# A change to a kernel

A Trainium2 kernel in raw Bass. Each change is traced through the code before it is run; then its result is given, and at the end why.

## The inputs

The reference program's inputs, by name, type and shape:

~~~text
L0_attn_hidden_states: float32 [1, 2048, 128]
L0_attn_w_attn: float32 [128, 384]
L0_attn_b_attn: float32 [384]
L0_attn_w_proj: float32 [128, 128]
L0_attn_b_proj: float32 [128]
L0_ffn_w_gate: float32 [352, 128]
L0_ffn_w_up: float32 [352, 128]
L0_ffn_w_down: float32 [128, 352]
~~~

## The kernel

This version passes the check below.

~~~python
from contextlib import ExitStack
import concourse.bass as bass
from concourse import mybir
F32 = mybir.dt.float32
BF16 = mybir.dt.bfloat16
I32 = mybir.dt.int32
ALU = mybir.AluOpType
ACT = mybir.ActivationFunctionType
AX_X = mybir.AxisListType.X
P = 128
S, D = 2048, 128
NT = S // P
NH = 16
HD = D // NH
SCALE = float(HD) ** -0.5
GQ = 512
NG = S // GQ
TPG = GQ // P
NQ = NH // 4
PARTS = 3
ROWS = PARTS * PARTS * HD
ROWS_PAD = 96
MROW = ROWS_PAD
F = 352
BLK = 16
FCH = [(0, 128), (128, 128), (256, 96)]
XW = S + 6 * P + F
NB = XW // BLK
VC = HD + 1
RING = 4
NEG = -1e30
EPS = 1e-5
LIST = P * (S // P + 1)
BELOW_TIE = 1.0 - 3 * 2.0 ** -23
EXPONENT = 0x7F800000
ROUND = 1.5 * 2.0 ** 22
LEAD_STEPS = 5
DVE_SHARE = (1, 4)
def on_vector(n):
    num, den = DVE_SHARE
    return (n + 1) * num // den != n * num // den
def plan():
    units = [(g, hq) for g in range(NG) for hq in range(NQ)]
    steps = [(u, b) for u, (g, _) in enumerate(units) for b in reversed(range(TPG * g, NT))]
    maxes = []
    for u, (g, hq) in enumerate(units):
        for a in range(TPG):
            for j in range(4):
                for c in range(g, NG):
                    work = TPG - a if c == g else TPG
                    maxes.append((("max", u, a, j, c), work))
        maxes.append((("rows", u), 0))
    step_work = [4 * min(b - TPG * units[u][0] + 1, TPG) for u, b in steps]
    unit0 = sum(w for (u, b), w in zip(steps, step_work) if u == 0)
    lead = unit0 + LEAD_STEPS * 16
    order, done, ahead = [], 0, 0
    i = 0
    while ahead < lead:
        order.append(maxes[i][0])
        ahead += maxes[i][1]
        i += 1
    late = []
    for n in range(len(steps) + 4):
        if n < len(steps):
            order.append(("st",) + steps[n])
            done += step_work[n]
            while i < len(maxes) and ahead < done + lead:
                order.append(maxes[i][0])
                ahead += maxes[i][1]
                i += 1
        if 1 <= n <= len(steps):
            order.append(("weigh",) + steps[n - 1])
        for at, item in list(late):
            if at <= n:
                order.append(item)
                late.remove((at, item))
        if 2 <= n <= len(steps) + 1:
            u, b = steps[n - 2]
            order.append(("pv", u, b))
            if b == TPG * units[u][0]:
                late.append((n + 1, ("close", u)))
                if units[u][1] == NQ - 1:
                    late.append((n + 2, ("project", units[u][0])))
    order += [item for _, item in late]
    return units, steps, order
def build(nc, x, w_attn, b_attn, w_proj, b_proj, w_gate, w_up, w_down, out):
    units, steps, order = plan()
    max_items = [o for o in order if o[0] == "max"]
    max_no = {o: n for n, o in enumerate(max_items)}
    step_no = {s: n for n, s in enumerate(steps)}
    work_items = [o for o in order if o[0] in ("max", "rows")]
    work_no = {o: n for n, o in enumerate(work_items)}
    last_max = {u: max(max_no[o] for o in max_items if o[1] == u) for u in range(len(units))}
    pair_vec = [on_vector(n) for n in range(2 * len(steps))]
    def weighed(n, vec):
        return sum(1 for v in pair_vec[:n] if v == vec)
    def parts_of(u):
        g, hq = units[u]
        return g, hq, len(range(g, NG))
    with ExitStack() as ctx:
        def sb(name, shape, dt):
            return ctx.enter_context(nc.sbuf_tensor(name, shape, dt))
        def sem(name):
            return ctx.enter_context(nc.semaphore(name))
        psum = ctx.enter_context(nc.psum_tensor("psum", [P, 8, 512], F32))
        xin = sb("xin", [P, NT, D], F32)
        xw = sb("xw", [P, XW], F32)
        ring = sb("ring", [P, 2 * RING, 2, GQ], F32)
        ring_flat = ring[:].rearrange("p a b c -> p (a b c)")
        qv = ring_flat[:, 0:XW]
        qc = ring_flat[:, XW:2 * XW]
        xqT = ring_flat[:, XW:XW + S]
        kop = sb("kop", [P, NH, S], BF16)
        qop = sb("qop", [P, 2, NH, GQ], BF16)
        fbuf = ring_flat[:, 0:6 * F].rearrange("p (s k f) -> p s k f", s=2, k=3)
        dist = sb("dist", [P, S], F32)
        invd = sb("invd", [P, S // P + 1], F32)
        vaug = sb("vaug", [P, NT, VC * NH + 32 - VC], F32)
        xnT = sb("xnT", [P, S], F32)
        att = xnT[:, 0:GQ].rearrange("p (t d) -> p t d", d=D)
        attT = xnT[:, GQ:2 * GQ]
        rz = sb("rz", [P, TPG, 4], F32)
        osb = sb("osb", [P, 2, GQ], F32)
        hT = sb("hT", [P, 2, 3, P], F32)
        wa = sb("wa", [P, 3 * D], F32)
        wp = sb("wp", [P, D], F32)
        wgT = sb("wgT", [P, F], F32)
        wuT = sb("wuT", [P, F], F32)
        wdT = sb("wdT", [P, 3, D], F32)
        bqk = sb("bqk", [P, 2], F32)
        brow = sb("brow", [1, 2 * D], F32)
        ones = sb("ones", [1, P], F32)
        identf = sb("identf", [P, P], F32)
        identb = sb("identb", [P, P], BF16)
        tri_q = sb("tri_q", [P, P], BF16)
        tri_k = sb("tri_k", [P, P], BF16)
        st1 = sb("st1", [P, 6, NT], F32)
        amax = sb("amax", [P, NB], F32)
        sc = sb("sc", [P, NB], F32)
        famax = sb("famax", [P, 2, F // BLK], F32)
        fsc = sb("fsc", [P, 2, F // BLK], F32)
        qf = osb
        qr = ring_flat[:, 2 * XW:2 * XW + 2 * GQ].rearrange("p (t n) -> p t n", t=2)
        qpart = sb("qpart", [P, 2, PARTS, GQ], BF16)
        mxp = sb("mxp", [P, 2, TPG * 4, NG], F32)
        mneg = sb("mneg", [P, 2, TPG, 4], F32)
        mres = sb("mres", [P, 2, 2, TPG, 4], F32)
        mpart = sb("mpart", [P, 2, TPG, PARTS, 4], BF16)
        mrow = sb("mrow", [4 * PARTS, 2, GQ], BF16)
        inv_dram = nc.dram_tensor("inv_dram", [P * (S // P + 1)], F32, kind="Internal").ap()
        rows_dram = nc.dram_tensor("rows_dram", [P * LIST], F32, kind="Internal").ap()
        parts_dram = nc.dram_tensor("parts_dram", [2, PARTS, P, S], BF16, kind="Internal").ap()
        x_loaded = sem("x_loaded")
        w_loaded = sem("w_loaded")
        zeroed = sem("zeroed")
        pool_seq = sem("pool_seq")
        consts_ready = sem("consts_ready")
        iota_ready = sem("iota_ready")
        inv_ready = sem("inv_ready")
        inv_stored = sem("inv_stored")
        dist_loaded = sem("dist_loaded")
        vec_seq = sem("vec_seq")
        var_ready = sem("var_ready")
        std_ready = sem("std_ready")
        xn_ready = sem("xn_ready")
        xnT_psum = sem("xnT_psum")
        xnT_ready = sem("xnT_ready")
        qkv_psum = sem("qkv_psum")
        qk_f32 = sem("qk_f32")
        part1_ready = sem("part1_ready")
        rest1_ready = sem("rest1_ready")
        part2_ready = sem("part2_ready")
        part3_ready = sem("part3_ready")
        v_ready = sem("v_ready")
        parts_stored = [sem(f"parts_stored{i}") for i in range(2)]
        kop_loaded = [sem(f"kop_loaded{c}") for c in range(NG)]
        qop_loaded = [sem(f"qop_loaded{c}") for c in range(NG)]
        ones_rows = sem("ones_rows")
        round_ready = sem("round_ready")
        wq_ready = sem("wq_ready")
        xq_ready = sem("xq_ready")
        xqT_psum = sem("xqT_psum")
        xqT_ready = sem("xqT_ready")
        wT_psum = sem("wT_psum")
        wT_ready = sem("wT_ready")
        gu_psum = sem("gu_psum")
        eg_ready = sem("eg_ready")
        gu_used = sem("gu_used")
        fround_ready = sem("fround_ready")
        hq_seq = sem("hq_seq")
        hq_ready = sem("hq_ready")
        hT_psum = sem("hT_psum")
        hT_ready = sem("hT_ready")
        down_psum = sem("down_psum")
        down_used = sem("down_used")
        act_seq = sem("act_seq")
        scores_psum = sem("scores_psum")
        max_used = sem("max_used")
        mparts_ready = sem("mparts_ready")
        mT_psum = sem("mT_psum")
        mT_ready = sem("mT_ready")
        mrow_loaded = [sem(f"mrow_loaded{i}") for i in range(2)]
        st_psum = sem("st_psum")
        exp_done = sem("exp_done")
        weighed_vec = sem("weighed_vec")
        weighed_pool = sem("weighed_pool")
        pv_done = sem("pv_done")
        o_ready = sem("o_ready")
        oT_psum = sem("oT_psum")
        att_ready = sem("att_ready")
        attT_psum = sem("attT_psum")
        attT_ready = sem("attT_ready")
        proj_psum = sem("proj_psum")
        fin_ready = sem("fin_ready")
        stored = sem("stored")
        block = ctx.enter_context(nc.Block())
        def work_bank(n):
            return 4 + n % 2
        def out_bank(u):
            return 6 + u % 2
        x_t = x[0].rearrange("(t p) d -> p t d", p=P)
        out_t = out[0].rearrange("(t p) d -> p t d", p=P)
        N_W = 10
        def load_qop(sp, g):
            cols = slice(GQ * g, GQ * (g + 1))
            if g < 2:
                sp.wait_ge(ones_rows, 1)
            sp.wait_ge(parts_stored[0], 16 * (g + 1))
            for i in range(PARTS):
                for j in range(PARTS):
                    r = HD * (PARTS * i + j)
                    sp.dma_start(qop[r:r + HD, g % 2, :, :],
                                 parts_dram[0, i, :, cols].rearrange("(h d) n -> d h n", d=HD)
                                 ).then_inc(qop_loaded[g], 16)
        def weigh(eng, ops, u, b, vec, signal):
            g = units[u][0]
            d = b - TPG * g
            n = P * min(d + 1, TPG)
            s = step_no[(u, b)]
            x0 = S - P - P * d
            for pr in range(2):
                k = 2 * s + pr
                if pair_vec[k] != vec:
                    continue
                eng.wait_ge(exp_done, k + 1)
                slot = ring[:, k % (2 * RING), :, 0:n]
                w = dist[:, x0:x0 + n].rearrange("p (o n) -> p o n", o=1).to_broadcast([P, 2, n])
                ops.tensor_tensor(slot, slot, w, ALU.mult).then_inc(signal, 1)
        @block.sync
        def _(sp):
            for c in range(NG):
                sp.dma_start(xin[:, TPG * c:TPG * (c + 1), :], x_t[:, TPG * c:TPG * (c + 1), :]).then_inc(x_loaded, 16)
            sp.dma_start(wa[:], w_attn).then_inc(w_loaded, 16)
            sp.dma_start(bqk[:], b_attn[0:2 * D].rearrange("(t p) -> p t", p=P),
                         allow_slow_non_contiguous=True).then_inc(w_loaded, 16)
            sp.dma_start(brow[:, 0:D], b_attn[2 * D:3 * D].rearrange("(a n) -> a n", a=1)).then_inc(w_loaded, 16)
            sp.dma_start(brow[:, D:2 * D], b_proj.rearrange("(a n) -> a n", a=1)).then_inc(w_loaded, 16)
            sp.wait_ge(zeroed, 1)
            for m, w in enumerate((w_gate, w_up)):
                o = S + 3 * P * m
                sp.dma_start(xw[:, o:o + 2 * P].rearrange("p (t k) -> p t k", t=2),
                             w[0:2 * P, :].rearrange("(t p) k -> p t k", p=P)).then_inc(w_loaded, 16)
                sp.dma_start(xw[0:F - 2 * P, o + 2 * P:o + 3 * P], w[2 * P:F, :]).then_inc(w_loaded, 16)
            sp.dma_start(xw[:, S + 6 * P:XW], w_down).then_inc(w_loaded, 16)
            sp.dma_start(wp[:], w_proj).then_inc(w_loaded, 16)
            sp.wait_ge(inv_ready, 1)
            sp.dma_start(inv_dram.rearrange("(p n) -> p n", p=P), invd[:]).then_inc(inv_stored, 16)
            sp.wait_ge(inv_stored, 16)
            sp.dma_start(rows_dram.rearrange("(c y) -> c y", c=P),
                         bass.AP(inv_dram.tensor, 0, [[0, P], [1, LIST]])).then_inc(inv_stored, 16)
            sp.wait_ge(inv_stored, 32)
            sp.dma_start(dist[:], bass.AP(rows_dram.tensor, P - 1, [[LIST - 1, P], [1, S]])).then_inc(dist_loaded, 16)
            for c in range(NG):
                cols = slice(GQ * c, GQ * (c + 1))
                for t in range(2):
                    n = 2 * c + t
                    sp.wait_ge(part3_ready, n + 1)
                    sp.dma_start(parts_dram[t, :, :, cols].rearrange("i p n -> p i n"),
                                 qpart[:, t]).then_inc(parts_stored[t], 16)
                sp.wait_ge(parts_stored[1], 16 * (c + 1))
                if c == 0:
                    sp.wait_ge(ones_rows, 1)
                for i in range(PARTS):
                    for j in range(PARTS):
                        r = HD * (PARTS * i + j)
                        sp.dma_start(kop[r:r + HD, :, cols],
                                     parts_dram[1, j, :, cols].rearrange("(h d) n -> d h n", d=HD)
                                     ).then_inc(kop_loaded[c], 16)
                if c == 0:
                    load_qop(sp, 0)
            sp.wait_ge(parts_stored[0], 16 * NG)
            load_qop(sp, 1)
            for o in order:
                if o[0] == "rows":
                    u = o[1]
                    g, hq, _ = parts_of(u)
                    sp.wait_ge(mT_ready, u + 1)
                    for i in range(PARTS):
                        sp.dma_start(qop[MROW + i:MROW + i + 1, g % 2, 4 * hq:4 * hq + 4, :],
                                     mrow[4 * i:4 * i + 4, u % 2, :]).then_inc(mrow_loaded[u % 2], 16)
                if o[0] == "st" and o[2] == TPG * units[o[1]][0] and units[o[1]][1] == NQ - 1:
                    g = units[o[1]][0]
                    if g + 2 < NG:
                        sp.wait_ge(st_psum, 2 * (step_no[(o[1], o[2])] + 1))
                        load_qop(sp, g + 2)
                if o[0] == "project":
                    g = o[1]
                    sp.wait_ge(fin_ready, g + 1)
                    sp.dma_start(out_t[:, TPG * g:TPG * (g + 1), :],
                                 xin[:, TPG * g:TPG * (g + 1), :]).then_inc(stored, 16)
            sp.wait_ge(stored, 16 * NG)
        @block.gpsimd
        def _(pool):
            g_ = nc.gpsimd
            g_.memset(xw[:, S:S + 6 * P], 0.0).then_inc(zeroed, 1)
            g_.memset(ones[:], 1.0).then_inc(pool_seq, 1)
            g_.memset(identf[:], 0.0).then_inc(pool_seq, 1)
            g_.memset(identb[:], 0.0).then_inc(pool_seq, 1)
            g_.memset(tri_q[:], 0.0).then_inc(pool_seq, 1)
            g_.memset(tri_k[:], 0.0).then_inc(pool_seq, 1)
            g_.memset(mxp[:].rearrange("p a b c -> p (a b c)"), NEG).then_inc(pool_seq, 1)
            pool.wait_ge(pool_seq, 6)
            for m in (identf, identb):
                g_.affine_select(out=m[:], in_=m[:], compare_op=ALU.not_equal, fill=1.0, base=0,
                                 pattern=[[-1, P]], channel_multiplier=1).then_inc(consts_ready, 1)
            g_.affine_select(out=tri_q[:], in_=tri_q[:], compare_op=ALU.is_ge, fill=NEG, base=0,
                             pattern=[[1, P]], channel_multiplier=-1).then_inc(consts_ready, 1)
            g_.affine_select(out=tri_k[:], in_=tri_k[:], compare_op=ALU.is_ge, fill=NEG, base=0,
                             pattern=[[-1, P]], channel_multiplier=1).then_inc(consts_ready, 1)
            g_.memset(vaug[:].rearrange("p a b -> p (a b)"), 1.0).then_inc(consts_ready, 1)
            g_.iota(invd[:].bitcast(I32), pattern=[[-1, S // P + 1]], base=S,
                    channel_multiplier=-(S // P + 1)).then_inc(iota_ready, 1)
            pool.wait_ge(iota_ready, 1)
            pool.wait_ge(consts_ready, 5)
            g_.memset(kop[64:P].rearrange("p a b -> p (a b)").bitcast(F32), 0.0).then_inc(pool_seq, 1)
            pool.wait_ge(pool_seq, 7)
            g_.memset(qop[64:P].rearrange("p s a b -> p (s a b)").bitcast(F32), 0.0).then_inc(pool_seq, 1)
            pool.wait_ge(pool_seq, 8)
            g_.memset(kop[MROW:MROW + PARTS].rearrange("p a b -> p (a b)").bitcast(F32),
                      1.0019378662109375).then_inc(ones_rows, 1)
            pool.wait_ge(ones_rows, 1)
            pool.wait_ge(round_ready, 1)
            w = slice(S, XW)
            wb = slice(S // BLK, NB)
            g_.tensor_tensor(qv[:, w], qv[:, w], qc[:, w], ALU.add).then_inc(pool_seq, 1)
            pool.wait_ge(pool_seq, 9)
            g_.tensor_tensor(qv[:, w], qv[:, w], qc[:, w], ALU.subtract).then_inc(pool_seq, 1)
            pool.wait_ge(pool_seq, 10)
            g_.tensor_tensor(qv[:, w].rearrange("p (a b) -> p a b", b=BLK), qv[:, w].rearrange("p (a b) -> p a b", b=BLK),
                             sc[:, wb].rearrange("p (a o) -> p a o", o=1).to_broadcast([P, NB - S // BLK, BLK]),
                             ALU.mult).then_inc(wq_ready, 1)
            for t in range(NT):
                s = t % 2
                pool.wait_ge(fround_ready, t + 1)
                g_.tensor_tensor(fbuf[:, s, 2], fbuf[:, s, 2], fbuf[:, s, 0], ALU.add).then_inc(hq_seq, 1)
                pool.wait_ge(hq_seq, 2 * t + 1)
                g_.tensor_tensor(fbuf[:, s, 2], fbuf[:, s, 2], fbuf[:, s, 0], ALU.subtract).then_inc(hq_seq, 1)
                pool.wait_ge(hq_seq, 2 * t + 2)
                g_.tensor_tensor(fbuf[:, s, 2].rearrange("p (a b) -> p a b", b=BLK),
                                 fbuf[:, s, 2].rearrange("p (a b) -> p a b", b=BLK),
                                 fsc[:, s].rearrange("p (a o) -> p a o", o=1).to_broadcast([P, F // BLK, BLK]),
                                 ALU.mult).then_inc(hq_ready, 1)
            pool.wait_ge(dist_loaded, 16)
            for o in order:
                if o[0] == "weigh":
                    weigh(pool, g_, o[1], o[2], False, weighed_pool)
        @block.scalar
        def _(act):
            a_ = nc.scalar
            act.wait_ge(var_ready, 1)
            a_.activation(st1[:, 3], st1[:, 2], ACT.Sqrt).then_inc(std_ready, 1)
            for c in range(NG):
                act.wait_ge(xnT_psum, c + 1)
                a_.activation(xnT[:, GQ * c:GQ * (c + 1)], psum[:, c, :], ACT.Identity).then_inc(xnT_ready, 1)
            act.wait_ge(w_loaded, 16 * N_W)
            for c in range(NG):
                for t in range(2):
                    n = 2 * c + t
                    act.wait_ge(qkv_psum, 3 * c + t + 1)
                    if c >= 1:
                        act.wait_ge(part3_ready, n - 1)
                    a_.activation(qf[:, t], psum[:, 4 + t, :], ACT.Identity, bias=bqk[:, t:t + 1]).then_inc(qk_f32, 1)
                    act.wait_ge(qk_f32, n + 1)
                    if c >= 1:
                        act.wait_ge(parts_stored[t], 16 * c)
                    a_.activation(qpart[:, t, 0], qf[:, t], ACT.Identity).then_inc(part1_ready, 1)
                    act.wait_ge(rest1_ready, n + 1)
                    a_.activation(qpart[:, t, 1], qr[:, t], ACT.Identity).then_inc(part2_ready, 1)
                act.wait_ge(qkv_psum, 3 * c + 3)
                act.wait_ge(consts_ready, 5)
                for a in range(TPG):
                    ins = a_.activation(
                        vaug[:, TPG * c + a, 0:VC * NH].rearrange("p (h e) -> p h e", e=VC)[:, :, 0:HD],
                        psum[:, 6, P * a:P * (a + 1)].rearrange("p (h d) -> p h d", d=HD), ACT.Identity)
                ins.then_inc(v_ready, 1)
            act.wait_ge(wT_psum, 3)
            a_.activation(wgT[:], psum[:, 7, 0:F], ACT.Identity).then_inc(wT_ready, 1)
            a_.activation(wuT[:], psum[:, 4, 0:F], ACT.Identity).then_inc(wT_ready, 1)
            for m, (_, k) in enumerate(FCH):
                ins = a_.activation(wdT[0:k, m], psum[0:k, 5, P * m:P * (m + 1)], ACT.Identity)
                ins.then_inc(wT_ready, 1)
            for c in range(NG):
                act.wait_ge(xqT_psum, c + 1)
                a_.activation(xqT[:, GQ * c:GQ * (c + 1)], psum[:, c, :], ACT.Identity).then_inc(xqT_ready, 1)
            for t in range(NT + 1):
                if t < NT:
                    act.wait_ge(gu_psum, t + 1)
                    if t >= 2:
                        act.wait_ge(hq_ready, t - 1)
                    a_.activation(fbuf[:, t % 2, 0], psum[:, 2 * (t % 2), 0:F], ACT.Sigmoid).then_inc(eg_ready, 1)
                if t >= 1:
                    q = t - 1
                    act.wait_ge(hT_psum, q + 1)
                    if q >= 2:
                        act.wait_ge(down_psum, q - 1)
                    for m, (_, k) in enumerate(FCH):
                        ins = a_.activation(hT[0:k, q % 2, m], psum[0:k, 4 + q % 2, P * m:P * (m + 1)], ACT.Identity)
                    ins.then_inc(hT_ready, 1)
            for o in order:
                if o[0] == "st":
                    _, u, b = o
                    s = step_no[(u, b)]
                    n = P * min(b - TPG * units[u][0] + 1, TPG)
                    for pr in range(2):
                        k = 2 * s + pr
                        act.wait_ge(st_psum, k + 1)
                        if s >= RING:
                            act.wait_ge(pv_done, s - RING + 1)
                        a_.activation(ring[:, k % (2 * RING), :, 0:n], psum[:, 2 * pr:2 * pr + 2, 0:n],
                                      ACT.Exp, scale=SCALE).then_inc(exp_done, 1)
                if o[0] == "rows":
                    u = o[1]
                    act.wait_ge(mT_psum, u + 1)
                    if u >= 2:
                        act.wait_ge(mrow_loaded[u % 2], 16 * PARTS * (u // 2))
                    w = work_no[o]
                    a_.activation(mrow[:, u % 2, :], psum[0:4 * PARTS, work_bank(w), 0:GQ // 2].bitcast(BF16),
                                  ACT.Identity).then_inc(mT_ready, 1)
                if o[0] == "project":
                    g = o[1]
                    act.wait_ge(attT_psum, g + 1)
                    if g >= 1:
                        act.wait_ge(proj_psum, g)
                    a_.activation(attT, psum[:, out_bank(4 * g + 3), :], ACT.Identity).then_inc(attT_ready, 1)
                if o[0] == "close":
                    u = o[1]
                    act.wait_ge(pv_done, step_no[(u, TPG * units[u][0])] + 1)
                    if u >= 2:
                        act.wait_ge(att_ready, u - 1)
                    a_.activation(osb[:, u % 2], psum[:, out_bank(u), :], ACT.Identity).then_inc(o_ready, 1)
        @block.vector
        def _(vec):
            v_ = nc.vector
            count = [0]
            def seq(ins):
                count[0] += 1
                ins.then_inc(vec_seq, 1)
                vec.wait_ge(vec_seq, count[0])
            def spread(ap, n, k):
                return ap.rearrange("p (a o) -> p a o", o=1).to_broadcast([P, n, k])
            xn = xw[:, 0:S].rearrange("p (t d) -> p t d", d=D)
            sq = ring_flat[:, S:2 * S].rearrange("p (t d) -> p t d", d=D)
            vec.wait_ge(x_loaded, 16 * NG)
            seq(v_.tensor_reduce(st1[:, 0], xin[:], AX_X, ALU.add))
            seq(v_.tensor_scalar(st1[:, 1], st1[:, 0], 1.0 / D, None, ALU.mult))
            seq(v_.tensor_tensor(xn, xin[:], spread(st1[:, 1], NT, D), ALU.subtract))
            seq(v_.tensor_tensor(sq, xn, xn, ALU.mult))
            seq(v_.tensor_reduce(st1[:, 0], sq, AX_X, ALU.add))
            v_.tensor_scalar(st1[:, 2], st1[:, 0], 1.0 / D, EPS, ALU.mult, ALU.add).then_inc(var_ready, 1)
            vec.wait_ge(std_ready, 1)
            seq(v_.reciprocal(st1[:, 4], st1[:, 3]))
            seq(v_.tensor_tensor(st1[:, 4], st1[:, 4], st1[:, 2], ALU.mult))
            seq(v_.tensor_tensor(st1[:, 5], st1[:, 4], st1[:, 3], ALU.add))
            seq(v_.tensor_scalar(st1[:, 4], st1[:, 5], 0.5, None, ALU.mult))
            seq(v_.reciprocal(st1[:, 5], st1[:, 4]))
            v_.tensor_tensor(xn, xn, spread(st1[:, 5], NT, D), ALU.mult).then_inc(xn_ready, 1)
            vec.wait_ge(iota_ready, 1)
            seq(v_.tensor_copy(invd[:], invd[:].bitcast(I32)))
            seq(v_.tensor_scalar(invd[:], invd[:], 1.0, None, ALU.max))
            v_.reciprocal(invd[:], invd[:]).then_inc(inv_ready, 1)
            vec.wait_ge(w_loaded, 16 * N_W)
            vec.wait_ge(xn_ready, 1)
            blocks = xw[:].rearrange("p (a b) -> p a b", b=BLK)
            seq(v_.tensor_reduce(amax[:], blocks, AX_X, ALU.max, apply_absolute_value=True))
            seq(v_.tensor_scalar(sc[:], amax[:], 1.0 / 6.0, 1e-12, ALU.mult, ALU.max))
            seq(v_.reciprocal(amax[:], sc[:]))
            seq(v_.scalar_tensor_tensor(out=qv.rearrange("p (a b) -> p a b", b=BLK), in0=blocks, scalar=BELOW_TIE,
                                        in1=spread(amax[:], NB, BLK), op0=ALU.mult, op1=ALU.mult))
            seq(v_.tensor_scalar(qc.bitcast(I32), qv.bitcast(I32), EXPONENT, None, ALU.bitwise_and))
            count[0] += 1
            v_.tensor_scalar(qc, qc, 1.0, ROUND, ALU.max, ALU.mult).then_inc(round_ready, 1)
            count[0] -= 1
            vec.wait_ge(round_ready, 1)
            xs = slice(0, S)
            seq(v_.tensor_tensor(qv[:, xs], qv[:, xs], qc[:, xs], ALU.add))
            seq(v_.tensor_tensor(qv[:, xs], qv[:, xs], qc[:, xs], ALU.subtract))
            v_.tensor_tensor(qv[:, xs].rearrange("p (a b) -> p a b", b=BLK), qv[:, xs].rearrange("p (a b) -> p a b", b=BLK),
                             spread(sc[:, 0:S // BLK], S // BLK, BLK), ALU.mult).then_inc(xq_ready, 1)
            for n in range(2 * NG):
                t = n % 2
                vec.wait_ge(part1_ready, n + 1)
                v_.tensor_tensor(qr[:, t], qf[:, t], qpart[:, t, 0], ALU.subtract).then_inc(rest1_ready, 1)
                vec.wait_ge(part2_ready, n + 1)
                v_.tensor_tensor(qpart[:, t, 2], qr[:, t], qpart[:, t, 1], ALU.subtract).then_inc(part3_ready, 1)
            fb = F // BLK
            for t in range(NT + 2):
                if t < NT:
                    s = t % 2
                    e, h, v = (fbuf[:, s, i] for i in range(3))
                    c = e
                    vec.wait_ge(eg_ready, t + 1)
                    seq(v_.tensor_tensor(h, psum[:, 2 * s, 0:F], e, ALU.mult))
                    count[0] += 1
                    v_.tensor_tensor(h, h, psum[:, 2 * s + 1, 0:F], ALU.mult).then_inc(gu_used, 1)
                    count[0] -= 1
                    vec.wait_ge(gu_used, t + 1)
                    hb = h.rearrange("p (a b) -> p a b", b=BLK)
                    if t >= 2:
                        vec.wait_ge(hT_psum, t - 1)
                    seq(v_.tensor_reduce(famax[:, s], hb, AX_X, ALU.max, apply_absolute_value=True))
                    seq(v_.tensor_scalar(fsc[:, s], famax[:, s], 1.0 / 6.0, 1e-12, ALU.mult, ALU.max))
                    seq(v_.reciprocal(famax[:, s], fsc[:, s]))
                    seq(v_.scalar_tensor_tensor(out=v.rearrange("p (a b) -> p a b", b=BLK), in0=hb, scalar=BELOW_TIE,
                                                in1=spread(famax[:, s], fb, BLK), op0=ALU.mult, op1=ALU.mult))
                    seq(v_.tensor_scalar(c.bitcast(I32), v.bitcast(I32), EXPONENT, None, ALU.bitwise_and))
                    v_.tensor_scalar(c, c, 1.0, ROUND, ALU.max, ALU.mult).then_inc(fround_ready, 1)
                if t >= 2:
                    q = t - 2
                    vec.wait_ge(down_psum, q + 1)
                    v_.tensor_tensor(xin[:, q], psum[:, 6 + q % 2, 0:D], xin[:, q], ALU.add).then_inc(down_used, 1)
            vec.wait_ge(dist_loaded, 16)
            for o in order:
                if o[0] == "max":
                    _, u, a, j, c = o
                    g = units[u][0]
                    m = max_no[o]
                    n = GQ - P * a if c == g else GQ
                    vec.wait_ge(scores_psum, m + 1)
                    v_.tensor_reduce(mxp[:, u % 2, 4 * a + j, c - g:c - g + 1], psum[:, work_bank(work_no[o]), 0:n],
                                     AX_X, ALU.max).then_inc(max_used, 1)
                if o[0] == "rows":
                    u = o[1]
                    s = u % 2
                    g, hq, nc_ = parts_of(u)
                    vec.wait_ge(max_used, last_max[u] + 1)
                    flat = mneg[:, s].rearrange("p a j -> p (a j)")
                    seq(v_.tensor_reduce(flat, mxp[:, s, :, 0:nc_], AX_X, ALU.max, negate=True))
                    if u >= 2:
                        vec.wait_ge(mT_psum, u - 1)
                    seq(v_.tensor_copy(mpart[:, s, :, 0], mneg[:, s]))
                    seq(v_.tensor_tensor(mres[:, s, 0], mneg[:, s], mpart[:, s, :, 0], ALU.subtract))
                    seq(v_.tensor_copy(mpart[:, s, :, 1], mres[:, s, 0]))
                    v_.tensor_tensor(mpart[:, s, :, 2], mres[:, s, 0], mpart[:, s, :, 1],
                                     ALU.subtract).then_inc(mparts_ready, 1)
                if o[0] == "weigh":
                    weigh(vec, v_, o[1], o[2], True, weighed_vec)
                if o[0] == "close":
                    u = o[1]
                    g, hq, _ = parts_of(u)
                    vec.wait_ge(oT_psum, u + 1)
                    if g >= 1 and hq == 0:
                        vec.wait_ge(attT_psum, g)
                    o4 = psum[:, out_bank(u), :].rearrange("p (t j e) -> p t j e", t=TPG, j=4)
                    seq(v_.reciprocal(rz[:], o4[:, :, :, HD]))
                    v_.tensor_tensor(att[:, :, 32 * hq:32 * hq + 32].rearrange("p t (j d) -> p t j d", d=HD),
                                     o4[:, :, :, 0:HD],
                                     rz[:].rearrange("p t (j o) -> p t j o", o=1).to_broadcast([P, TPG, 4, HD]),
                                     ALU.mult).then_inc(att_ready, 1)
                if o[0] == "project":
                    g = o[1]
                    res = xin[:, TPG * g:TPG * (g + 1), :]
                    vec.wait_ge(proj_psum, g + 1)
                    v_.tensor_tensor(res, psum[:, out_bank(4 * g + 3), :].rearrange("p (t d) -> p t d", d=D), res,
                                     ALU.add).then_inc(fin_ready, 1)
        @block.tensor
        def _(pe):
            mm = nc.tensor.matmul
            pe.wait_ge(consts_ready, 5)
            pe.wait_ge(xn_ready, 1)
            for t in range(NT):
                ins = nc.tensor.transpose(psum[:, t // TPG, P * (t % TPG):P * (t % TPG + 1)],
                                          xw[:, P * t:P * (t + 1)], identf[:])
                if t % TPG == TPG - 1:
                    ins.then_inc(xnT_psum, 1)
            pe.wait_ge(w_loaded, 16 * N_W)
            for c in range(NG):
                pe.wait_ge(xnT_ready, c + 1)
                for t in range(2):
                    if c >= 1:
                        pe.wait_ge(qk_f32, 2 * (c - 1) + t + 1)
                    mm(psum[:, 4 + t, :], wa[:, D * t:D * (t + 1)], xnT[:, GQ * c:GQ * (c + 1)],
                       start=True, stop=True).then_inc(qkv_psum, 1)
                if c >= 1:
                    pe.wait_ge(v_ready, c)
                for a in range(TPG):
                    o = psum[:, 6, P * a:P * (a + 1)]
                    mm(o, xnT[:, GQ * c + P * a:GQ * c + P * (a + 1)], wa[:, 2 * D:3 * D], start=True, stop=False)
                    ins = mm(o, ones[:], brow[:, 0:D], start=False, stop=True)
                ins.then_inc(qkv_psum, 1)
            pe.wait_ge(wq_ready, 1)
            pe.wait_ge(qk_f32, 2 * NG)
            for m, bank in ((0, 7), (1, 4)):
                for i, (o, k) in enumerate(FCH):
                    c0 = S + 3 * P * m + P * i
                    ins = nc.tensor.transpose(psum[:, bank, o:o + k], qv[0:k, c0:c0 + P], identf[0:k, 0:k])
                ins.then_inc(wT_psum, 1)
            for i, (o, k) in enumerate(FCH):
                c0 = S + 6 * P + o
                ins = nc.tensor.transpose(psum[0:k, 5, P * i:P * (i + 1)], qv[:, c0:c0 + k], identf[:])
            ins.then_inc(wT_psum, 1)
            pe.wait_ge(xq_ready, 1)
            pe.wait_ge(xnT_ready, NG)
            for t in range(NT):
                ins = nc.tensor.transpose(psum[:, t // TPG, P * (t % TPG):P * (t % TPG + 1)],
                                          qv[:, P * t:P * (t + 1)], identf[:])
                if t % TPG == TPG - 1:
                    ins.then_inc(xqT_psum, 1)
            pe.wait_ge(wT_ready, 3)
            pe.wait_ge(xqT_ready, NG)
            def gate_up(t):
                if t >= 2:
                    pe.wait_ge(gu_used, t - 1)
                b = 2 * (t % 2)
                mm(psum[:, b, 0:F], xqT[:, P * t:P * (t + 1)], wgT[:], start=True, stop=True)
                mm(psum[:, b + 1, 0:F], xqT[:, P * t:P * (t + 1)], wuT[:], start=True, stop=True).then_inc(gu_psum, 1)
            def hidden_transposed(t):
                pe.wait_ge(hq_ready, t + 1)
                if t >= 2:
                    pe.wait_ge(hT_ready, t - 1)
                for i, (o, k) in enumerate(FCH):
                    ins = nc.tensor.transpose(psum[0:k, 4 + t % 2, P * i:P * (i + 1)],
                                              fbuf[:, t % 2, 2, o:o + k], identf[:])
                ins.then_inc(hT_psum, 1)
            def down(t):
                pe.wait_ge(hT_ready, t + 1)
                if t >= 2:
                    pe.wait_ge(down_used, t - 1)
                elif t == 0:
                    pe.wait_ge(v_ready, NG)
                o = psum[:, 6 + t % 2, 0:D]
                for i, (_, k) in enumerate(FCH):
                    mm(o, hT[0:k, t % 2, i], wdT[0:k, i], start=(i == 0), stop=False)
                mm(o, ones[:], brow[:, D:2 * D], start=False, stop=True).then_inc(down_psum, 1)
            gate_up(0)
            gate_up(1)
            for t in range(NT):
                hidden_transposed(t)
                if t + 2 < NT:
                    gate_up(t + 2)
                down(t)
            def work_free(n):
                if n < 2:
                    pe.wait_ge(hT_ready, NT)
                    return
                prev = work_items[n - 2]
                if prev[0] == "max":
                    pe.wait_ge(max_used, max_no[prev] + 1)
                else:
                    pe.wait_ge(mT_ready, prev[1] + 1)
            seen_k = [False] * NG
            seen_q = [False] * NG
            for o in order:
                if o[0] == "max":
                    _, u, a, j, c = o
                    g, hq, _ = parts_of(u)
                    h = 4 * hq + j
                    if not seen_q[g]:
                        seen_q[g] = True
                        pe.wait_ge(qop_loaded[g], 16 * 9)
                    if not seen_k[c]:
                        seen_k[c] = True
                        pe.wait_ge(kop_loaded[c], 16 * 9)
                    w = work_no[o]
                    work_free(w)
                    k0 = P * (TPG * g + a) if c == g else GQ * c
                    n = GQ * (c + 1) - k0
                    ins = mm(psum[:, work_bank(w), 0:n], qop[0:ROWS_PAD, g % 2, h, P * a:P * (a + 1)],
                             kop[0:ROWS_PAD, h, k0:k0 + n], start=True, stop=(c != g))
                    if c == g:
                        ins = mm(psum[:, work_bank(w), 0:P], identb[:], tri_q[:], start=False, stop=True)
                    ins.then_inc(scores_psum, 1)
                if o[0] == "rows":
                    u = o[1]
                    w = work_no[o]
                    work_free(w)
                    pe.wait_ge(mparts_ready, u + 1)
                    rows = psum[0:4 * PARTS, work_bank(w), 0:GQ // 2].bitcast(BF16)
                    for a in range(TPG):
                        ins = nc.tensor.transpose(rows[:, P * a:P * (a + 1)],
                                                  mpart[:, u % 2, a].rearrange("p i j -> p (i j)"), identb[:])
                    ins.then_inc(mT_psum, 1)
                if o[0] == "st":
                    _, u, b = o
                    g, hq, _ = parts_of(u)
                    s = step_no[(u, b)]
                    d = b - TPG * g
                    n = P * min(d + 1, TPG)
                    if b == NT - 1:
                        pe.wait_ge(mrow_loaded[u % 2], 16 * PARTS * (u // 2 + 1))
                    if s == 0:
                        pe.wait_ge(gu_used, NT)
                    for pr in range(2):
                        if s >= 1:
                            pe.wait_ge(exp_done, 2 * (s - 1) + pr + 1)
                        for jj in range(2):
                            h = 4 * hq + 2 * pr + jj
                            ins = mm(psum[:, 2 * pr + jj, 0:n], kop[:, h, P * b:P * (b + 1)],
                                     qop[:, g % 2, h, 0:n], start=True, stop=(d >= TPG))
                            if d < TPG:
                                ins = mm(psum[:, 2 * pr + jj, P * d:P * (d + 1)], identb[:], tri_k[:],
                                         start=False, stop=True)
                        ins.then_inc(st_psum, 1)
                if o[0] == "pv":
                    _, u, b = o
                    g, hq, _ = parts_of(u)
                    s = step_no[(u, b)]
                    n = P * min(b - TPG * g + 1, TPG)
                    pe.wait_ge(weighed_vec, weighed(2 * s + 2, True))
                    pe.wait_ge(weighed_pool, weighed(2 * s + 2, False))
                    if b == NT - 1:
                        if u < 2:
                            pe.wait_ge(down_used, NT)
                        else:
                            pe.wait_ge(att_ready, u - 1)
                        if u % 4 == 1 and u >= 5:
                            pe.wait_ge(fin_ready, g)
                    for j in range(4):
                        h = 4 * hq + j
                        ins = mm(psum[32 * j:32 * j + 32, out_bank(u), 0:n], vaug[:, b, VC * h:VC * h + 32],
                                 ring[:, (2 * s + j // 2) % (2 * RING), j % 2, 0:n],
                                 start=(b == NT - 1), stop=(b == TPG * g))
                    ins.then_inc(pv_done, 1)
                if o[0] == "close":
                    u = o[1]
                    pe.wait_ge(o_ready, u + 1)
                    for a in range(TPG):
                        ins = nc.tensor.transpose(psum[:, out_bank(u), P * a:P * (a + 1)],
                                                  osb[:, u % 2, P * a:P * (a + 1)], identf[:])
                    ins.then_inc(oT_psum, 1)
                if o[0] == "project":
                    g = o[1]
                    bank = out_bank(4 * g + 3)
                    pe.wait_ge(att_ready, 4 * g + 4)
                    for a in range(TPG):
                        ins = nc.tensor.transpose(psum[:, bank, P * a:P * (a + 1)], att[:, a], identf[:])
                    ins.then_inc(attT_psum, 1)
                    pe.wait_ge(attT_ready, g + 1)
                    for a in range(TPG):
                        ins = mm(psum[:, bank, P * a:P * (a + 1)], attT[:, P * a:P * (a + 1)], wp[:],
                                 start=True, stop=True)
                    ins.then_inc(proj_psum, 1)
_INS = ['L0_attn_hidden_states', 'L0_attn_w_attn', 'L0_attn_b_attn', 'L0_attn_w_proj', 'L0_attn_b_proj',
        'L0_ffn_w_gate', 'L0_ffn_w_up', 'L0_ffn_w_down']
_OUTS = [((1, S, D), 'float32')]
def kernel(**inputs):
    import numpy as _np
    import concourse.bacc as _bacc
    from concourse import mybir as _mybir
    from concourse.bass_utils import run_bass_kernel_spmd as _run
    nc = _bacc.Bacc("TRN2", target_bir_lowering=False, num_devices=1)
    arrays, args = {}, []
    for name in _INS:
        a = _np.ascontiguousarray(inputs[name])
        arrays[f"in_{name}_dram"] = a
        args.append(nc.dram_tensor(f"in_{name}_dram", a.shape, _mybir.dt.from_np(a.dtype), kind="ExternalInput").ap())
    for i, (shape, dtype) in enumerate(_OUTS):
        dt = _mybir.dt.from_np(_np.dtype(dtype))
        args.append(nc.dram_tensor(f"out_{i}_dram", shape, dt, kind="ExternalOutput").ap())
    build(nc, *args)
    r = _run(nc, [arrays], core_ids=[0])
    got = tuple(r.results[0][f"out_{i}_dram"] for i in range(len(_OUTS)))
    return got[0]
~~~

## The check

Each version is built for the chip and then run in the instruction-level simulator with its race detector on. The run must end, and the outputs must be finite and agree with the reference within bounds. A version can fail by a data race, a semaphore race, a deadlock, NaN or inf, wrong values, a read of memory that it has not written, or a refusal by the build. The simulator fills memory that was never written with NaN and refuses most reads of bytes that still belong to an earlier tile. The race detector takes semaphore waits and drains, with what follows from them, as order. Queue order serves between TensorE's matmuls and transposes, except in the row-tile case below; on another engine it does not order a compute instruction's write after an earlier compute instruction's read, whatever the distance. It also counts as data races, when nothing orders them, two engines on one PSUM bank and 32-partition quadrant, reads included; two matmuls from different row tiles of one tiling mode into one bank and quadrant; and two Pool instructions in which different Q7 cores both read or both write the same 16 partitions, the cores being counted from each operand's start partition. A wait on an engine's compute instruction covers its earlier compute instructions. Most reads of SBUF or PSUM bytes last written under another tensor's name are refused, padding included.

## Change 1, to the kernel above

~~~diff
--- before.py
+++ after.py
@@ -27,7 +27,8 @@
 XW = S + 6 * P + F
 NB = XW // BLK
 VC = HD + 1
-RING = 4
+RING = 5
+LAG = 3
 NEG = -1e30
 EPS = 1e-5
 LIST = P * (S // P + 1)
@@ -35,7 +36,7 @@
 EXPONENT = 0x7F800000
 ROUND = 1.5 * 2.0 ** 22
 LEAD_STEPS = 5
-DVE_SHARE = (1, 4)
+DVE_SHARE = (1, 3)
 def on_vector(n):
     num, den = DVE_SHARE
     return (n + 1) * num // den != n * num // den
@@ -52,6 +53,7 @@
         maxes.append((("rows", u), 0))
     step_work = [4 * min(b - TPG * units[u][0] + 1, TPG) for u, b in steps]
     unit0 = sum(w for (u, b), w in zip(steps, step_work) if u == 0)
+    total = sum(w for _, w in maxes)
     lead = unit0 + LEAD_STEPS * 16
     order, done, ahead = [], 0, 0
     i = 0
@@ -60,27 +62,42 @@
         ahead += maxes[i][1]
         i += 1
     late = []
-    for n in range(len(steps) + 4):
+    for n in range(len(steps) + LAG + 1):
+        goal = ahead
         if n < len(steps):
-            order.append(("st",) + steps[n])
             done += step_work[n]
-            while i < len(maxes) and ahead < done + lead:
+            goal = min(done + lead, total)
+        start = ahead
+        def some_maxes(share):
+            nonlocal i, ahead
+            while i < len(maxes) and ahead < start + share * (goal - start):
                 order.append(maxes[i][0])
                 ahead += maxes[i][1]
                 i += 1
+        if n < len(steps):
+            order.append(("st",) + steps[n] + (0,))
+        some_maxes(0.25)
         if 1 <= n <= len(steps):
             order.append(("weigh",) + steps[n - 1])
+        some_maxes(0.5)
+        if n < len(steps):
+            order.append(("st",) + steps[n] + (1,))
+        some_maxes(0.75)
         for at, item in list(late):
             if at <= n:
                 order.append(item)
                 late.remove((at, item))
-        if 2 <= n <= len(steps) + 1:
-            u, b = steps[n - 2]
+        if LAG <= n < len(steps) + LAG:
+            u, b = steps[n - LAG]
             order.append(("pv", u, b))
             if b == TPG * units[u][0]:
                 late.append((n + 1, ("close", u)))
                 if units[u][1] == NQ - 1:
                     late.append((n + 2, ("project", units[u][0])))
+        some_maxes(1.0)
+    while i < len(maxes):
+        order.append(maxes[i][0])
+        i += 1
     order += [item for _, item in late]
     return units, steps, order
 def build(nc, x, w_attn, b_attn, w_proj, b_proj, w_gate, w_up, w_down, out):
@@ -105,7 +122,7 @@
         psum = ctx.enter_context(nc.psum_tensor("psum", [P, 8, 512], F32))
         xin = sb("xin", [P, NT, D], F32)
         xw = sb("xw", [P, XW], F32)
-        ring = sb("ring", [P, 2 * RING, 2, GQ], F32)
+        ring = sb("ring", [P, 8, 2, GQ], F32)
         ring_flat = ring[:].rearrange("p a b c -> p (a b c)")
         qv = ring_flat[:, 0:XW]
         qc = ring_flat[:, XW:2 * XW]
@@ -232,6 +249,11 @@
                     sp.dma_start(qop[r:r + HD, g % 2, :, :],
                                  parts_dram[0, i, :, cols].rearrange("(h d) n -> d h n", d=HD)
                                  ).then_inc(qop_loaded[g], 16)
+        def slot(k):
+            r = k % (2 * RING)
+            if r < 8:
+                return ring[:, r]
+            return xw[:, 2 * GQ * (r - 8):2 * GQ * (r - 7)].rearrange("p (j n) -> p j n", j=2)
         def weigh(eng, ops, u, b, vec, signal):
             g = units[u][0]
             d = b - TPG * g
@@ -243,9 +265,9 @@
                 if pair_vec[k] != vec:
                     continue
                 eng.wait_ge(exp_done, k + 1)
-                slot = ring[:, k % (2 * RING), :, 0:n]
+                probs = slot(k)[:, :, 0:n]
                 w = dist[:, x0:x0 + n].rearrange("p (o n) -> p o n", o=1).to_broadcast([P, 2, n])
-                ops.tensor_tensor(slot, slot, w, ALU.mult).then_inc(signal, 1)
+                ops.tensor_tensor(probs, probs, w, ALU.mult).then_inc(signal, 1)
         @block.sync
         def _(sp):
             for c in range(NG):
@@ -298,7 +320,7 @@
                     for i in range(PARTS):
                         sp.dma_start(qop[MROW + i:MROW + i + 1, g % 2, 4 * hq:4 * hq + 4, :],
                                      mrow[4 * i:4 * i + 4, u % 2, :]).then_inc(mrow_loaded[u % 2], 16)
-                if o[0] == "st" and o[2] == TPG * units[o[1]][0] and units[o[1]][1] == NQ - 1:
+                if o[0] == "st" and o[3] == 1 and o[2] == TPG * units[o[1]][0] and units[o[1]][1] == NQ - 1:
                     g = units[o[1]][0]
                     if g + 2 < NG:
                         sp.wait_ge(st_psum, 2 * (step_no[(o[1], o[2])] + 1))
@@ -418,16 +440,15 @@
                     ins.then_inc(hT_ready, 1)
             for o in order:
                 if o[0] == "st":
-                    _, u, b = o
+                    _, u, b, pr = o
                     s = step_no[(u, b)]
                     n = P * min(b - TPG * units[u][0] + 1, TPG)
-                    for pr in range(2):
-                        k = 2 * s + pr
-                        act.wait_ge(st_psum, k + 1)
-                        if s >= RING:
-                            act.wait_ge(pv_done, s - RING + 1)
-                        a_.activation(ring[:, k % (2 * RING), :, 0:n], psum[:, 2 * pr:2 * pr + 2, 0:n],
-                                      ACT.Exp, scale=SCALE).then_inc(exp_done, 1)
+                    k = 2 * s + pr
+                    act.wait_ge(st_psum, k + 1)
+                    if s >= RING:
+                        act.wait_ge(pv_done, s - RING + 1)
+                    a_.activation(slot(k)[:, :, 0:n], psum[:, 2 * pr:2 * pr + 2, 0:n],
+                                  ACT.Exp, scale=SCALE).then_inc(exp_done, 1)
                 if o[0] == "rows":
                     u = o[1]
                     act.wait_ge(mT_psum, u + 1)
@@ -690,26 +711,25 @@
                                                   mpart[:, u % 2, a].rearrange("p i j -> p (i j)"), identb[:])
                     ins.then_inc(mT_psum, 1)
                 if o[0] == "st":
-                    _, u, b = o
+                    _, u, b, pr = o
                     g, hq, _ = parts_of(u)
                     s = step_no[(u, b)]
                     d = b - TPG * g
                     n = P * min(d + 1, TPG)
-                    if b == NT - 1:
+                    if b == NT - 1 and pr == 0:
                         pe.wait_ge(mrow_loaded[u % 2], 16 * PARTS * (u // 2 + 1))
                     if s == 0:
                         pe.wait_ge(gu_used, NT)
-                    for pr in range(2):
-                        if s >= 1:
-                            pe.wait_ge(exp_done, 2 * (s - 1) + pr + 1)
-                        for jj in range(2):
-                            h = 4 * hq + 2 * pr + jj
-                            ins = mm(psum[:, 2 * pr + jj, 0:n], kop[:, h, P * b:P * (b + 1)],
-                                     qop[:, g % 2, h, 0:n], start=True, stop=(d >= TPG))
-                            if d < TPG:
-                                ins = mm(psum[:, 2 * pr + jj, P * d:P * (d + 1)], identb[:], tri_k[:],
-                                         start=False, stop=True)
-                        ins.then_inc(st_psum, 1)
+                    if s >= 1:
+                        pe.wait_ge(exp_done, 2 * (s - 1) + pr + 1)
+                    for jj in range(2):
+                        h = 4 * hq + 2 * pr + jj
+                        ins = mm(psum[:, 2 * pr + jj, 0:n], kop[:, h, P * b:P * (b + 1)],
+                                 qop[:, g % 2, h, 0:n], start=True, stop=(d >= TPG))
+                        if d < TPG:
+                            ins = mm(psum[:, 2 * pr + jj, P * d:P * (d + 1)], identb[:], tri_k[:],
+                                     start=False, stop=True)
+                    ins.then_inc(st_psum, 1)
                 if o[0] == "pv":
                     _, u, b = o
                     g, hq, _ = parts_of(u)
@@ -727,7 +747,7 @@
                     for j in range(4):
                         h = 4 * hq + j
                         ins = mm(psum[32 * j:32 * j + 32, out_bank(u), 0:n], vaug[:, b, VC * h:VC * h + 32],
-                                 ring[:, (2 * s + j // 2) % (2 * RING), j % 2, 0:n],
+                                 slot(2 * s + j // 2)[:, j % 2, 0:n],
                                  start=(b == NT - 1), stop=(b == TPG * g))
                     ins.then_inc(pv_done, 1)
                 if o[0] == "close":
~~~

### Trace

1. The diff in order.
 - Constants: `RING` 4 to 5, new `LAG = 3`, `DVE_SHARE` 1/4 to 1/3.
 - `plan()`: adds `total`, spreads maxes through `some_maxes`, splits `st` into halves carrying `pr`, makes `pv` lag by 3, and adds a trailing drain of `maxes`.
 - `ring`: literal 8 slots, same size as before.
 - `slot(k)`: remainders 8 and 9 map to `xw[:, 0:2048]`.
 - `weigh`: uses `slot(k)`.
 - Sync: the `load_qop` trigger also asks for `o[3] == 1`.
 - Scalar `st`: one half per item.
 - Tensor `st`: one half per item, with the `mrow_loaded` wait only at `pr == 0`.
 - `pv`: reads `slot(2 * s + j // 2)`.

2. Slots and bounds. With `RING = 5`, `k % 10` is 0..9. For r=8 the slice is `xw[:, 0:1024]`, for r=9 `xw[:, 1024:2048]`, and `XW` is 2048+768+352 = 3168. Both fit. The ring stays at 8*2*512 = 8192 elements, and `qr` ends at 2*3168+1024 = 7360. No space is added.

3. Does the first Exp into `xw` (s=4, k=8) race with older accesses to it? TensorE transposes of `xw[:, P * t:P * (t + 1)]` end in `xnT_psum`, which ScalarE waits to 4. VectorE's reads of `blocks` precede `xq_ready`, which TensorE awaits before the transposes that give `xqT_psum`, and ScalarE awaits that too. The weight DMAs land at columns from S on. The chain orders every old access first.

4. Slot reuse. Exp of step s, for s>=5, waits `pv_done >= s - 4`, meaning step s-5 has been consumed. Exp k=10 (s=5) takes r=0 after `pv_done` 1. At s=80, k=160 again takes r=0 and awaits 76, covering step 75 (k=150). At s=159 the wait is 155. In plan order, pv of s-5 is at iteration s-2, before st of s. `pv` itself awaits both weighed counts through 2*s+2, so the in-place multiplication is also finished. Each read spans the same 0:n that Exp wrote. This closes.

5. Engine share. `pair_vec` and `weighed` both derive from `on_vector`, so counts at 1/3 agree: k=0,1 go to Pool, k=2 to Vector. Pool products start at partition 0 on every operand, so each core keeps its own 16 partitions. All these operands are in SBUF and legal for Pool.

6. Split st. TensorE awaits `exp_done` at 2*(s-1)+pr+1 before rewriting banks 2*pr and 2*pr+1. At s=1, pr=0 that is 1, and at pr=1 it is 2. `st_psum` still increments once per half, in k order, and ScalarE waits k+1. Work between halves uses banks 4 and 5 for maxes and rows, and 6 and 7 for outputs, each with its old waits. The `load_qop` trigger at half 1 awaits 2*(s+1), both halves. No fault here.

7. Are `close` and `project` still ordered with the larger lag? pv(u,last) at iteration n puts close at n+1 and project at n+2, appended by `at <= n`. The final pv is at n=162, close at 163 inside `range(164)`, project appended after. The next use of the same output bank is two units later, at least four steps on. TensorE's waits on `att_ready` and `fin_ready` point backwards in the order.

8. Are all maxes and rows of a unit emitted before its first st? Unit work for max is 40+64*(3-g): 232, 168, 104, 40. Step work per unit gives the same numbers, so `unit0` = 232 and `lead` = 232+80 = 312. The initial loop emits while `ahead < 312`: unit 0's 232 is passed, ("rows", 0) has weight 0 and is emitted since 232 < 312, and unit 1 begins. In a middle trip, at unit 8's start `done` is 4*232+4*168 = 1600, so `ahead` has reached 1912. Unit 8's last max ends at 1704, so ("rows", 8) is out. Good for middle units.

9. The last unit. `total` = 4*(232+168+104+40) = 2176. The goal is now `goal = min(done + lead, total)`, and the loop condition is `ahead < start + share * (goal - start)`, at share 1.0 exactly `ahead < goal`. The last max of unit 15 brings `ahead` to exactly 2176, as the weights are the terms of `total`. The next entry is ("rows", 15), weight 0. Its condition is 2176 < goal with goal at most 2176: false. Smaller shares give no larger bound.

10. Can a later trip emit it? From then on `start` = 2176 and `goal` = 2176, so every `some_maxes` stops at once. For n >= 160, `goal = ahead`, the same result. Only `while i < len(maxes)` after the `for` emits it, following all st and pv items. The old condition `ahead < done + lead` had no cap and emitted it when `done + lead` exceeded 2176.

11. Who waits for it? There are 4*(16+12+8+4) = 160 steps, and unit 15 starts at step 156. On TensorE, st of (15, b=15, pr=0) runs `pe.wait_ge(mrow_loaded[u % 2], 16 * PARTS * (u // 2 + 1))`, here `mrow_loaded[1]` >= 48*8 = 384. The odd units 1 to 13 are seven, giving 336. The remaining 48 come only from sync's ("rows", 15).

12. Could sync reach it anyway? Sync first waits `mT_ready >= 16`, from ScalarE's rows item, which awaits `mT_psum >= 16`. That increment is on TensorE's transposes for ("rows", 15), after st of unit 15 in TensorE's own program. TensorE is stopped at the 384 wait, so it never issues them. ScalarE also waits for the unit's `st_psum`. The cycle is closed on every schedule.

13. Earlier faults? `nonlocal i, ahead` binds `plan`'s variables, and `goal` and `start` are read in the same iteration, so the Python order builds. `qop` reuse for g=2 is loaded at `done` 928, while its first max comes no earlier than `done` about 1288. For g=3 those are 1600 and about 1704. Sync's load is ahead in both, with `st_psum` guarding old readers.

14. Weighing. The riskiest new memory access, Exp into `xw`, is ordered by `xnT_psum` and `xqT_psum`. Nothing found would stop the run before step 156. There the missing ("rows", 15) leaves `mrow_loaded[1]` at 336 against 384, a certain circular wait. The forecast is a hang at the last unit.

Verdict before the run: it deadlocks (chance of passing: 3 in 100).

### Result

The version deadlocked.

~~~text
DeadlockException: Deadlock detected!
simulate(): machine quiescent with 18 timeline(s) still parked — deadlock:
  core 0 I-2064: parked on SemWait { wait: SyncWait { sync_type: semaphore, id: 158, ant_name: Some("st_psum"), wait_mode: sem_ge_imm, wait_value: Some(313), wait_reg: None }, receive_overhead_ns: 4 }
  core 0 I-242: parked on SemWait { wait: SyncWait { sync_type: semaphore, id: 155, ant_name: Some("mT_ready"), wait_mode: sem_ge_imm, wait_value: Some(16), wait_reg: None }, receive_overhead_ns: 0 }
  core 0 I-4202: parked on SemWait { wait: SyncWait { sync_type: semaphore, id: 159, ant_name: Some("exp_done"), wait_mode: sem_ge_imm, wait_value: Some(315), wait_reg: None }, receive_overhead_ns: 7 }
  core 0 I-800: parked on SemWait { wait: SyncWait { sync_type: semaphore, id: 159, ant_name: Some("exp_done"), wait_mode: sem_ge_imm, wait_value: Some(313), wait_reg: None }, receive_overhead_ns: 35 }
[cut]
~~~

## Trying a fix

Steps 9 to 12 hold: `mT_ready` 16 is sync's wait for ("rows", 15), which the cap at `total` holds back. Uncapped, it precedes step 156. The new share and lag also leave `rz` unordered between `close` 14 and 15, so `close` needs a wait on `att_ready`.

~~~diff
--- before.py
+++ after.py
@@ -54,5 +54,4 @@
     step_work = [4 * min(b - TPG * units[u][0] + 1, TPG) for u, b in steps]
     unit0 = sum(w for (u, b), w in zip(steps, step_work) if u == 0)
-    total = sum(w for _, w in maxes)
     lead = unit0 + LEAD_STEPS * 16
     order, done, ahead = [], 0, 0
@@ -67,5 +66,5 @@
         if n < len(steps):
             done += step_work[n]
-            goal = min(done + lead, total)
+            goal = done + lead
         start = ahead
         def some_maxes(share):
@@ -583,4 +582,6 @@
                         vec.wait_ge(attT_psum, g)
                     o4 = psum[:, out_bank(u), :].rearrange("p (t j e) -> p t j e", t=TPG, j=4)
+                    if u >= 1:
+                        vec.wait_ge(att_ready, u)
                     seq(v_.reciprocal(rz[:], o4[:, :, :, HD]))
                     v_.tensor_tensor(att[:, :, 32 * hq:32 * hq + 32].rearrange("p t (j d) -> p t j d", d=HD),
~~~

Before step 156 `done` is 2136, so the goal of 2448 exceeds 2176 and ("rows", 15) is out; other units keep a margin of at least 80. Step 159 has k=318 and 319, both Pool's, so no Vector product after `close` 14 orders its read of `rz` before `close` 15 overwrites it. The added wait counts only earlier Vector instructions and cannot block. The remaining risk is another ordering that the deadlock hid. Chance of passing: 88 in 100.

The patched version passed the check.

The run ends and the values agree, so the deadlock is cured; the patched version was not run on a chip. Removing the cap gives up only the pacing of the last maxes. The `att_ready` wait adds needed order for `close` 14 and 15 and gives up no part of the change. No run tested it alone, so the `rz` race is argued from the code and not proven. The trailing `while i < len(maxes)` now emits no item and could go.

## Why change 1 failed

A work-ahead loop has to hand out every item before its consumer, a zero-weight item at the exact end included. Where a strict comparison alone hands out such an item, the bound must therefore pass the sum of the weights. The old `ahead < done + lead` did pass it, and that alone protected ("rows", 15).

A chip would hang too: the code makes a circular semaphore wait, and the Trainium skill's page on debugging hangs names unsatisfiable waits as a cause.

The trace in hindsight. Steps 9 to 12 decided it, with the right cause, and the first run bears out that step 156 is reached.

Step 7 did not look at `rz`, where the code shows a second fault that the hang would have hidden; no run showed it. The product of `close` 14 reads `rz` at iteration 159, after Vector's weighing of k=317. At share 1/4, k=319 is Vector's, follows that close and is awaited by the last `pv`, so the read is ordered before `close` 15 writes. With a lag of 2, `close` 14 comes one iteration earlier and k=317 follows it. Only the new share and lag together leave the pair unordered. The patched version orders it with `vec.wait_ge(att_ready, u)`.

To carry over. When a work-ahead scheduler gets a capped goal and a strict comparison, check whether zero-weight items at the exact end are still emitted before their consumers. When work moves between engines, or to another place in the order, recheck write-after-read orders that rested on its semaphore.
